# A change to a kernel

A Trainium2 kernel in raw Bass. Each change is traced through the code before it is run; then its result is given, and at the end why.

## The inputs

From the reference program:

~~~python
kernel_name = 'mk_recurrent_d2_jaxref_r8_859c8b'
~~~

The reference program's inputs, by name, type and shape:

~~~text
L0_attn_x: float32 [2, 1024, 256]
L0_attn_Wqk: float32 [256, 256]
L0_attn_bqk: float32 [256]
L0_attn_Wv: float32 [256, 256]
L0_attn_bv: float32 [256]
L0_attn_Wu: float32 [256, 256]
L0_attn_bu: float32 [256]
L0_attn_Wo: float32 [256, 256]
L0_attn_bo: float32 [256]
L0_attn_ln_g: float32 [256]
L0_attn_ln_b: float32 [256]
L0_ffn_norm_w: float32 [256]
L0_ffn_gate_w: float32 [32, 256]
L0_ffn_w13: float32 [32, 256, 256]
L0_ffn_w2: float32 [32, 128, 256]
L0_ffn_shared_gate_w: float32 [256, 128]
L0_ffn_shared_up_w: float32 [256, 128]
L0_ffn_shared_down_w: float32 [128, 256]
L1_attn_W_xproj: float32 [160, 256]
L1_attn_W_dt: float32 [256, 128]
L1_attn_b_dt: float32 [256]
L1_attn_A_log: float32 [256, 16]
L1_attn_D_param: float32 [256]
L1_ffn_sw1: float32 [341, 256]
L1_ffn_sw2: float32 [256, 341]
L1_ffn_sw3: float32 [341, 256]
L1_ffn_ew1: float32 [8, 341, 256]
L1_ffn_ew2: float32 [8, 256, 341]
L1_ffn_ew3: float32 [8, 341, 256]
L1_ffn_wr: float32 [8, 256]
~~~

## The kernel

This version passes the check below. Parts that the changes do not touch are left out, as marked.

~~~python
from contextlib import ExitStack
import concourse.bass as bass
from concourse import mybir
F32 = mybir.dt.float32
BF16 = mybir.dt.bfloat16
I32 = mybir.dt.int32
U32 = mybir.dt.uint32
ALU = mybir.AluOpType
ACT = mybir.ActivationFunctionType
AX_X = mybir.AxisListType.X
P = 128
D = 256
KD = D // P
BATCH, SEQ = 2, 1024
TOK = BATCH * SEQ
NT = TOK // P
# ... lines 17 to 26 left out
EPS_LN = 1e-5
EPS_RMS = 1e-6
# ... lines 29 to 43 left out
def later(t, k):
    assert isinstance(t, int) or t.min_val >= k, (t.min_val, k)
    return not isinstance(t, int) or t >= k
def pipeline(eng, n, unroll, *stages, pause=None):
    peel = 1 if min(lead for lead, _ in stages) >= 0 else 2
    def step(i, c):
        for lead, f in stages:
            if not isinstance(i, int) or 0 <= i + lead < n:
                f(i + lead, (c + lead) % unroll)
    for i in range(-max(lead for lead, _ in stages), peel * unroll):
        step(i, i)
    last = n - unroll
    cut = pause[0] // unroll if pause else peel
    for lo, hi in ((peel, cut), (cut, last // unroll)):
        if hi > lo:
            with eng.Fori(lo, hi, 1) as block:
                for c in range(unroll):
                    step(block * unroll + c, c)
        if pause and lo == peel:
            pause[1]()
    for i in range(last, n - min(lead for lead, _ in stages)):
        step(i, i)
def two_layers(nc, x, w_qvu, b_qvu, w_o, rows4, gate0, moe0, moe1, w_xproj, w_dt, per_channel, wr, out):
# ... lines 67 to 69 left out
    with ExitStack() as ctx:
        def sb(name, shape, dt=F32):
            return ctx.enter_context(nc.sbuf_tensor(name, shape, dt))
        def sem(name):
            return ctx.enter_context(nc.semaphore(name))
        class Area:
            def __init__(self, tensor, at=0):
                self.tensor, self.at = tensor, at
            def take(self, *shape, dt=F32, parts=P):
                n = 1
                for s in shape:
                    n *= s
                floats = n if dt in (F32, I32, U32) else n // 2
                v = self.tensor[0:parts, self.at:self.at + floats]
                self.at += floats
                if dt != F32:
                    v = v.bitcast(dt)
                if len(shape) == 2:
                    v = v.rearrange("p (a b) -> p a b", a=shape[0])
                if len(shape) == 3:
                    v = v.rearrange("p (a b c) -> p a b c", a=shape[0], b=shape[1])
                return v
        W = sb("W", [P, SLOTS0 * WIDTH0])
        X = sb("X", [P, NT, D])
        AR_H = sb("AR_H", [P, NT * D])
        AR_T = sb("AR_T", [P, NT * D])
        AR_U = sb("AR_U", [P, NT * D])
        R = sb("R", [P, 6144])
        H = AR_H[:, :].rearrange("p (t d) -> p t d", t=NT)
        U = AR_U[:, :].rearrange("p (t d) -> p t d", t=NT)
        XT = AR_T[:, :].rearrange("p (k n) -> p k n", k=KD)
        DELTA = AR_H[:, :].rearrange("p (k n) -> p k n", k=KD)
        DU = AR_U[:, :].rearrange("p (k n) -> p k n", k=KD)
        MB_SIZE = 1024 + 512 + 2 * H1P + 2 * 3 * P + 1024
        MB = Area(sb("MB", [P, MB_SIZE]))
        ROWS = MB.take(4, D)
        ROWS_T = MB.take(2, D)
        HID = MB.take(2, H1P)
        HID_T = MB.take(2, 3 * P)
        OUTS = MB.take(4, D)
        MC = Area(MB.tensor)
        DIAG = MC.take(2, K0 * P)
        BASE = MC.take(2, D)
        XN1_S = MC.take(4, D)
        TOP1 = MC.take(NT, 8)
        TOP1_ID = MC.take(NT, 8, dt=U32)
        TOP1_IDF = MC.take(NT, 8)
# ... lines 117 to 123 stand in the diff
        BELOW = CO.take(P, dt=BF16)
        ONES = CO.take(P, dt=BF16)
        PICK = CO.take(2 * N_STATE, dt=BF16)
        IOTA_E = CO.take(E0)
        IOTA_T = CO.take(R0)
        STEPS = CO.take(NT)
        WEIGHT = CO.take(NT, K0)
        SLOT_IN = CO.take(K0, NT, dt=I32)
        SLOT_OUT = CO.take(K0, NT, dt=I32)
        W_AT = CO.take(TILES0 + 4, dt=I32)
        STAT = CO.take(4, 6)
        AGGR = CO.take(4, 2)
        MEAN_VAR = CO.take(NT, 2)
        RSTD = CO.take(NT)
        TOTAL = CO.take(NT)
        RRMS = CO.take(NT)
# ... lines 140 to 150 stand in the diff
        GATE0 = RA.take(KD, E0)
        B_QVU = RA.take(3 * D)
        ROW4 = RA.take(4, D)
        B_O, LN_G, LN_B, NORM_W = (ROW4[:, i, :] for i in range(4))
        TOP = RA.take(NT, 8)
        TOP_ID = RA.take(NT, 8, dt=U32)
        TOP_IDF = RA.take(NT, 8)
        XN_S = RA.take(2, D)
        H_S = RA.take(2, D)
        HT_S = RA.take(2, D)
        SMALL = RA.take(5, E0)
        assert RA.at <= 6144
        RC = Area(R)
        GOT = RC.take(4, K0 + 1, D)
        TANH = RC.take(2, D)
        XT1_S = RC.take(2, D)
        assert RC.at <= 6144
        RS = Area(R)
        C_SB = RS.take(2, SEQ)
        DA = RS.take(2, SEQ)
        Z = RS.take(2, SEQ)
        RD = Area(R)
        DELTA_R = RD.take(TOK)
        BC = RD.take(TOK)
        BC_HI = RD.take(TOK, dt=BF16)
        assert RD.at <= 6144
        WA = Area(W, LATE0 * WIDTH0)
        XT_S = WA.take(2, D)
        PRE = WA.take(2, 3 * D)
        ELU = WA.take(2, D)
        TH = WA.take(2, 2 * D)
        Q_S = WA.take(2, D)
        V_S = WA.take(2, D)
        QT_S = WA.take(2, D)
        Z_S = WA.take(2, D)
# ... lines 186 to 191 stand in the diff
        W_DT = WB.take(D)
        W_XP = WB.take(KD, RANK + 96)
        WR = WB.take(KD, E1)
        BC3 = WB.take(TOK, dt=BF16)
        assert WB.at <= SLOTS0 * WIDTH0
        PS = ctx.enter_context(nc.psum_tensor("PS", [P, 8, 512], F32))
        MIX_BANKS = ({"rows": (0, 5), "up": (1, 2), "hid": 3, "outs": (4, 6)},
                     {"rows": (0, 0), "up": (1, 1), "hid": 3, "outs": (4, 4)})
        O_BANKS = (0, 1, 6, 7)
        SUM_BANK = 2
        Y_BANKS = (0, 1, 6, 7)
        C_BANK, B_BANK = 5, 6
        x_loaded, small_loaded, attn_w_loaded = sem("x_loaded"), sem("small_loaded"), sem("attn_w_loaded")
        w0_loaded, w0_late = sem("w0_loaded"), sem("w0_late")
        zero_ready, zero_filled = sem("zero_ready"), sem("zero_filled")
        consts_ready, consts_cleared = sem("consts_ready"), sem("consts_cleared")
        rows_copied, h_stored = sem("rows_copied"), sem("h_stored")
        v_step = sem("v_step")
        h_ready, turned0, evac0, logits0 = sem("h_ready"), sem("turned0"), sem("evac0"), sem("logits0")
        st_a, st_b, st_c, xn_s_done = sem("st_a"), sem("st_b"), sem("st_c"), sem("xn_s_done")
        class Routing:
            def __init__(self, n):
                self.top, self.top_id = sem(f"top{n}"), sem(f"top_id{n}")
                self.diff, self.exps = sem(f"diff{n}"), sem(f"exps{n}")
                self.mask, self.ranks = sem(f"mask{n}"), sem(f"ranks{n}")
                self.slots, self.experts = sem(f"slots{n}"), sem(f"experts{n}")
                self.scattered = sem(f"scattered{n}")
        r0, r1 = Routing(0), Routing(1)
        xt_staged, qvu_ready, pre_ready, th_ready = sem("xt_staged"), sem("qvu_ready"), sem("pre_ready"), sem("th_ready")
        pre_done, elu_step, qv_ready = sem("pre_done"), sem("elu_step"), sem("qv_ready")
        kv_added, q_turned, qt_saved, kv_ready = sem("kv_added"), sem("q_turned"), sem("qt_saved"), sem("kv_ready")
        qt_staged, o_ready, z_step, z_ready = sem("qt_staged"), sem("o_ready"), sem("z_step"), sem("z_ready")
        z_turned, zt_ready, wo_done, s_ready = sem("z_turned"), sem("zt_ready"), sem("wo_done"), sem("s_ready")
        o_sums, o_stats, o_dev = sem("o_sums"), sem("o_stats"), sem("o_dev")
        class Mixture:
            def __init__(self, n):
# ... lines 228 to 233 left out
                self.half = sem(f"m{n}_half")
# ... lines 235 to 248 left out
                if n == 0:
                    self.base = sem("c0_base")
                    self.xn = sem("c0_xn")
                    self.turned = sem("c0_turned")
                    self.xt = sem("c0_xt")
                    self.logits = sem("c0_logits")
                else:
                    self.y_staged = sem("c1_y_staged")
                    self.y_rows = sem("c1_y_rows")
        c0, c1 = Combine(0), Combine(1)
        w1_loaded, small1_loaded, xn1_stored, out_stored = sem("w1_loaded"), sem("small1_loaded"), sem("xn1_stored"), sem("out_stored")
        xz_ready, dr_ready, bc_copied, bc_step, bc3_ready = sem("xz_ready"), sem("dr_ready"), sem("bc_copied"), sem("bc_step"), sem("bc3_ready")
        dl_psum, dl_exp, dl_max, dl_ln, dl_step, du_ready = sem("dl_psum"), sem("dl_exp"), sem("dl_max"), sem("dl_ln"), sem("dl_step"), sem("du_ready")
        a_exp, a_ready, act_step = sem("a_exp"), sem("a_ready"), sem("act_step")
        c_spread, b_spread, c_copied, da_ready = sem("c_spread"), sem("b_spread"), sem("c_copied"), sem("da_ready")
        bu_ready, scanned, hc_ready, y_added = sem("bu_ready"), sem("scanned"), sem("hc_ready"), sem("y_added")
        block = ctx.enter_context(nc.Block())
        def tiles_of(dram, t, n):
# ... lines 267 to 273 stand in the diff
            sp.dma_start(B_QVU, b_qvu[None, :].broadcast_to([P, 3 * D])).then_inc(attn_w_loaded, 16)
            sp.dma_start(W_O, w_o).then_inc(attn_w_loaded, 16)
            sp.wait_ge(zero_ready, 1)
            for j in range(R0 // 4):
                sp.dma_start(tiles_of(rows0, NT + 4 * j, 4), OUTS).then_inc(zero_filled, 16)
            sp.dma_start(W[:, 0:LATE0 * WIDTH0], moe0[:, 0:LATE0 * WIDTH0]).then_inc(w0_loaded, 16)
            sp.wait_ge(rows_copied, NT)
            sp.dma_start(tiles_of(rows0, 0, NT), H).then_inc(h_stored, 16)
            sp.wait_ge(s_ready, NT)
            def load_w0(first, n):
                at = bass.ds(first * WIDTH0, n * WIDTH0)
                sp.dma_start(W[:, at], moe0[:, at]).then_inc(w0_late, 16)
            def run_mixture(m, rows, outs, tiles, first_ready, routed_ready, between):
                def load(t, c):
                    if later(t, 4):
                        sp.wait_ge(m.turned, t - 2)
                    sp.dma_start(ROWS[:, c:c + 2, :], tiles_of(rows, t, 2)).then_inc(m.loaded[c // 2], 16)
# ... lines 291 to 314 left out
            def combine(c, outs, between):
                for i in range(4):
                    sp.dma_start(GOT[:, i, 0, :], outs[i * P:(i + 1) * P, :]).then_inc(c.shared[i], 16)
                with sp.Fori(1, NT // 4, 1) as b:
                    between(b)
                    for i in range(4):
                        sp.wait_ge(c.acc, 4 * b + (i - 3))
                        sp.dma_start(GOT[:, i, 0, :], outs[bass.ds((4 * b + i) * P, P), :]).then_inc(c.shared[i], 16)
            def load_w1(slot):
                at = bass.ds(slot * WIDTH1, WIDTH1)
                sp.dma_start(W[:, at], moe1[:, at]).then_inc(w1_loaded, 16)
# ... lines 326 to 337 left out
            assert late_slots % 2 == 0
# ... lines 339 to 365 left out
            for g in range(4):
                sp.wait_ge(c1.x, 4 * g + 4)
                sp.dma_start(out[:, 4 * g:4 * g + 4, :], X[:, 4 * g:4 * g + 4, :]).then_inc(out_stored, 16)
            sp.wait_ge(out_stored, 64)
        @block.gpsimd
        def _(pool):
# ... lines 372 to 377 left out
            pool.memset(EPS_COL, EPS_LN)
# ... lines 379 to 400 left out
            pool.iota(STEPS, pattern=[[P, NT]], base=0, channel_multiplier=0,
                      allow_small_or_imprecise_dtypes=True).then_inc(consts_ready, 1)
            def keep_h(t, c):
                pool.wait_ge(h_ready, t + 1)
                pool.wait_ge(consts_ready, 1)
                pool.tensor_copy(H[:, bass.ds(t, 1), :], H_S[:, c:c + 1, :]).then_inc(rows_copied, 1)
            pipeline(pool, NT, 2, (0, keep_h))
            def scatter(src, rows, choices, tiles, done):
                for t in range(NT):
                    for k in range(choices):
                        pool.indirect_dma_start(
                            out=rows, out_offset=bass.IndirectOffsetOnAxis(ap=SLOT_IN[:, k, t:t + 1], axis=0),
# ... lines 413 to 416 left out
            pool.wait_ge(rows_copied, NT)
            scatter(H, rows0, K0, TILES0, r0.scattered)
            def gather(c, outs, choices):
                for t in range(NT):
# ... lines 421 to 423 left out
                    for k in range(choices):
                        pool.indirect_dma_start(
                            out=GOT[:, i, 1 + k, :], out_offset=None, in_=outs,
                            in_offset=bass.IndirectOffsetOnAxis(ap=SLOT_OUT[:, k, t:t + 1], axis=0)).then_inc(c.got[i], 16)
# ... lines 428 to 433 left out
            def times_c(u, c):
                pool.wait_ge(scanned, u + 1)
                pool.wait_ge(c_copied, u + 2 - c % 2)
                pool.tensor_tensor(Z[:, c % 2, :], Z[:, c % 2, :], C_SB[:, c // 2, :], ALU.mult).then_inc(hc_ready, 1)
            pipeline(pool, UNITS, 4, (0, times_c))
# ... lines 439 to 472 left out
        def _(act):
            def save_t(t, c):
                act.wait_ge(turned0, t + 1)
# ... lines 476 to 478 left out
                act.copy(XT[:, :, bass.ds(t * P, P)],
                         PS[:, c, 0:D].rearrange("p (k n) -> p k n", k=KD)).then_inc(evac0, 1)
            pipeline(act, NT, 2, (0, save_t))
# ... lines 482 to 485 left out
            half = NT // BATCH
            def stage_xt(t, c):
                if later(t, 2):
                    act.wait_ge(qvu_ready, t - 1)
                act.wait_ge(evac0, NT)
                act.copy(XT_S[:, c, :].rearrange("p (k n) -> p k n", k=KD),
                         XT[:, :, bass.ds(t * P, P)]).then_inc(xt_staged, 1)
            def tables(t, c):
                act.wait_ge(pre_ready, t + 1)
                if later(t, 2):
                    act.wait_ge(qv_ready, t - 1)
                act.activation(TH[:, c, :], PRE[:, c, D:3 * D], ACT.Tanh, scale=0.5)
                act.activation(ELU[:, c, :], ELU[:, c, :], ACT.Exp).then_inc(th_ready, 1)
            def save_qt(t, c):
                act.wait_ge(q_turned, t + 1)
                act.wait_ge(xt_staged, t + 1)
                act.wait_ge(evac0, NT)
                act.copy(XT[:, :, bass.ds(t * P, P)],
# ... lines 504 to 510 stand in the diff
                act.wait_ge(qt_saved, NT)
                act.copy(QT_S[:, c % 2, :].rearrange("p (k n) -> p k n", k=KD),
                         XT[:, :, bass.ds(t * P, P)]).then_inc(qt_staged, 1)
            def copy_zt(t, c):
                act.wait_ge(z_turned, t + 1)
                if later(t, 2):
                    act.wait_ge(wo_done, t - 1)
                act.copy(ZT_S[:, c % 2, :], PS[:, 2 + c % 2, 0:D]).then_inc(zt_ready, 1)
            def deviation(t, c):
                act.wait_ge(o_stats, t + 1)
                act.activation(STAT[:, 2 + c % 2, 2:3], STAT[:, 2 + c % 2, 1:2], ACT.Sqrt, bias=EPS_COL).then_inc(o_dev, 1)
            pipeline(act, NT, 4, (3, stage_qt), (1, deviation), (0, copy_zt))
            rows_t, tanh, hid_t = mixture_scalar(act, m0, I0, 1, P)
            pipeline(act, TILES0, UNROLL, (2, rows_t), (1, tanh), (0, hid_t))
            def tanh_acc(cm, t, c):
                act.wait_ge(cm.acc, t + 1)
                if later(t, 2):
                    act.wait_ge(cm.x, t - 1)
                act.activation(TANH[:, c % 2, :], PS[:, SUM_BANK + c, 0:D], ACT.Tanh, scale=0.5).then_inc(cm.tanh, 1)
            def diagonals(cm, m, t, i, choices, tiles):
                act.wait_ge(consts_ready, 1)
# ... lines 532 to 538 left out
            def save_xt1(t, i):
# ... lines 540 to 543 left out
                act.copy(XT[:, :, bass.ds(t * P, P)],
                         PS[:, i, 0:D].rearrange("p (k n) -> p k n", k=KD)).then_inc(c0.xt, 1)
            pipeline(act, NT, 4, (2, lambda t, c: diagonals(c0, m0, t, c % 2, K0, TILES0)),
# ... lines 547 to 572 left out
            def decay(u, c):
# ... lines 574 to 578 left out
                act.activation(DA[:, c % 2, :], DELTA[:, c % 2, (c // 2) * SEQ:(c // 2 + 1) * SEQ], ACT.Exp,
                               scale=A_NEG[:, c % 2, bass.ds(n, 1)]).then_inc(da_ready, 1)
            rows_t, tanh, hid_t = mixture_scalar(act, m1, H1P, 3, HB)
            copy_outs = mixture_outs(act, m1)
            pipeline(act, TILES1, UNROLL, (2, rows_t), (1, decay), (1, tanh), (0, hid_t), (2, copy_c), (-1, copy_outs))
# ... lines 584 to 586 left out
            def stage_y(t, i):
# ... lines 588 to 590 left out
                act.copy(XT1_S[:, i, :].rearrange("p (k n) -> p k n", k=KD),
                         XT[:, :, bass.ds(t * P, P)]).then_inc(c1.y_staged, 1)
            pipeline(act, NT, 4, (2, lambda t, c: diagonals(c1, m1, t, c % 2, K1, TILES1)),
                     (2, lambda t, c: stage_y(t, c % 2)), (0, lambda t, c: tanh_acc(c1, t, c)))
        def mixture_vector(dve, m, up, scale_cols):
            bank = MIX_BANKS[m is m1]
            def gate(t, c):
                dve.wait_ge(m.tanh, t + 1)
                hid = HID[:, c % 2, 0:scale_cols]
                dve.scalar_tensor_tensor(out=hid, in0=hid, scalar=1.0, in1=PS[:, bank["up"][c % 2], 0:scale_cols],
                                         op0=ALU.add, op1=ALU.mult).then_inc(m.half, 1)
                dve.wait_ge(m.half, t + 1)
                dve.tensor_tensor(hid, hid, up(c), ALU.mult).then_inc(m.gated, 1)
            return gate
        @block.vector
        def _(dve):
            steps = [0]
            def link(ins):
# ... lines 609 to 616 stand in the diff
                    n[0] += 1
                    ins.then_inc(sem, 1)
                    dve.wait_ge(consts_ready, 1)
                    dve.wait_ge(sem, start + n[0])
                return then, n
            def rsqrt(then, y, v, tmp):
                then(dve.tensor_scalar(y.bitcast(I32), v.bitcast(I32), 1, None, ALU.logical_shift_right))
                then(dve.tensor_scalar(y.bitcast(I32), y.bitcast(I32), -1.0, float(0x5f3759df), ALU.mult, ALU.add))
                for _ in range(3):
                    then(dve.tensor_tensor(tmp, y, y, ALU.mult))
                    then(dve.tensor_tensor(tmp, tmp, v, ALU.mult))
                    then(dve.tensor_scalar(tmp, tmp, -0.5, 1.5, ALU.mult, ALU.add))
# ... lines 629 to 667 stand in the diff
                def pick(t):
                    dve.max(top[:, t, :], logits[:, t * experts:(t + 1) * experts]).then_inc(r.top, 1)
                    dve.wait_ge(r.top, t + 1)
                    dve.max_index(top_id[:, t, :], top[:, t, :],
                                  logits[:, t * experts:(t + 1) * experts]).then_inc(r.top_id, 1)
                for t in range(NT):
                    pick(t)
                dve.wait_ge(r.top_id, NT)
                a = Area(*area)
                chosen = a.take(choices, NT, experts)
                slot = a.take(NT, experts)
                cut = a.take(NT, experts)
                mask = cut.rearrange("p t e -> p (t e)")[:, 0:NT * experts // 2].bitcast(BF16)
                w = WEIGHT[:, :, 0:choices]
                dve.tensor_tensor(w, top[:, :, 0:choices], top[:, :, 0:1].broadcast_to([P, NT, choices]),
                                  ALU.subtract).then_inc(r.diff, 1)
                link(dve.tensor_copy(top_idf, top_id))
# ... lines 685 to 687 left out
                link(last)
                mask3 = mask.rearrange("p (t e) -> p t e", e=experts)
                if choices == 4:
                    dve.tensor_tensor(slot, chosen[:, 0, :, :], chosen[:, 1, :, :], ALU.add)
                    last = dve.tensor_tensor(cut, chosen[:, 2, :, :], chosen[:, 3, :, :], ALU.add)
                    link(last)
                    link(dve.tensor_tensor(slot, slot, cut, ALU.add))
                    dve.tensor_copy(mask3, slot).then_inc(r.mask, 1)
                else:
                    dve.tensor_tensor(mask3, chosen[:, 0, :, :], chosen[:, 1, :, :], ALU.add).then_inc(r.mask, 1)
                dve.wait_ge(r.exps, 1)
                total = small[:, 0, 0:NT] if experts >= NT else TOTAL
                link(dve.tensor_reduce(total, w, AX_X, ALU.add))
                link(dve.reciprocal(total, total))
                link(dve.tensor_scalar(total, total, 0.5, None, ALU.mult))
                link(dve.tensor_tensor(w, w, total[:, :, None].broadcast_to([P, NT, choices]), ALU.mult))
# ... lines 704 to 706 left out
                link(dve.tensor_scalar(counts, count, float(cap), None, ALU.min))
                above = slot.rearrange("p t e -> p (t e)")[:, 0:experts * most].rearrange("p (e m) -> p e m", m=most)
                link(dve.tensor_tensor(above, counts[:, :, None].broadcast_to([P, experts, most]),
                                       STEPS[:, None, 0:most].broadcast_to([P, experts, most]), ALU.is_gt))
                link(dve.tensor_reduce(tiles, above, AX_X, ALU.add))
                link(dve.memset(ones, 1.0))
                link(dve.tensor_tensor_scan(ends, ones, tiles, 0.0, ALU.mult, ALU.add))
                link(dve.tensor_tensor(start, ends, tiles, ALU.subtract))
                link(dve.tensor_scalar(start, start, float(P), float(TOK), ALU.mult, ALU.add))
                rank3 = rank.rearrange("p (t e) -> p t e", e=experts)
                if cap < TOK:
                    link(dve.tensor_scalar(cut, rank3, float(cap - 1), DROPPED, ALU.is_gt, ALU.mult))
                    link(dve.scalar_tensor_tensor(out=slot, in0=rank3, scalar=float(cap - 1), in1=cut,
                                                  op0=ALU.min, op1=ALU.add))
                    link(dve.tensor_tensor(slot, slot, start[:, None, :].broadcast_to([P, NT, experts]), ALU.add))
                else:
                    link(dve.tensor_tensor(slot, rank3, start[:, None, :].broadcast_to([P, NT, experts]), ALU.add))
                for k in range(choices):
                    last = dve.tensor_tensor(chosen[:, k, :, :], chosen[:, k, :, :], slot, ALU.mult)
                link(last)
# ... lines 727 to 729 left out
                link(dve.tensor_reduce(mine, chosen, AX_X, ALU.add))
                if cap < TOK:
                    dve.tensor_scalar(over, mine, DROPPED, -DROPPED, ALU.is_ge, ALU.mult)
                    link(dve.tensor_copy(SLOT_IN[:, 0:choices, :], mine))
                    link(dve.tensor_tensor(mine, mine, over, ALU.add))
                    link(dve.tensor_copy(SLOT_OUT[:, 0:choices, :], mine))
                else:
                    dve.tensor_copy(SLOT_IN[:, 0:choices, :], mine)
                    link(dve.tensor_copy(SLOT_OUT[:, 0:choices, :], mine))
                b = Area(*area)
# ... lines 740 to 744 left out
                link(dve.tensor_reduce(which, past, AX_X, ALU.add))
                link(dve.tensor_scalar(which, which, float(experts - 1), 1.0, ALU.min, ALU.add))
                dve.tensor_scalar(W_AT[0:1, 1 + NT:1 + NT + routed], which, float(width), None, ALU.mult).then_inc(r.experts, 1)
            dve.wait_ge(consts_ready, 1)
            routing(r0, PS[:, 7, :], logits0, E0, K0, CAP0, R0, TOP, TOP_ID, TOP_IDF, SMALL, (W, RT0),
                    PS[:, 6, :], PS[:, 5, 0:E0], WIDTH0)
            dve.wait_ge(attn_w_loaded, 48)
            dve.wait_ge(r0.experts, 1)
            def bias_qvu(t, c):
                dve.wait_ge(qvu_ready, t + 1)
                if later(t, 2):
                    dve.wait_ge(qv_ready, t - 1)
                for lo, hi, bank in ((0, 2 * D, 0), (2 * D, 3 * D, 1)):
                    last = dve.tensor_tensor(PRE[:, c, lo:hi], PS[:, 2 * c + bank, 0:hi - lo], B_QVU[:, lo:hi], ALU.add)
                last.then_inc(pre_done, 1)
                dve.wait_ge(pre_done, t + 1)
                dve.tensor_scalar(ELU[:, c, :], PRE[:, c, 0:D], 0.0, None, ALU.min).then_inc(pre_ready, 1)
            def make_qvu(t, c):
                dve.wait_ge(th_ready, t + 1)
                if later(t, 2):
                    dve.wait_ge(kv_added, t - 1)
                dve.scalar_tensor_tensor(out=Q_S[:, c, :], in0=PRE[:, c, 0:D], scalar=0.0, in1=ELU[:, c, :],
                                         op0=ALU.max, op1=ALU.add).then_inc(elu_step, 1)
                dve.scalar_tensor_tensor(out=V_S[:, c, :], in0=TH[:, c, 0:D], scalar=1.0, in1=PRE[:, c, D:2 * D],
                                         op0=ALU.add, op1=ALU.mult)
                dve.scalar_tensor_tensor(out=U[:, t, :], in0=TH[:, c, D:2 * D], scalar=1.0, in1=PRE[:, c, 2 * D:3 * D],
                                         op0=ALU.add, op1=ALU.mult)
                dve.wait_ge(elu_step, t + 1)
                dve.tensor_scalar(Q_S[:, c, :], Q_S[:, c, :], -1.0, None, ALU.add).then_inc(qv_ready, 1)
                if isinstance(t, int) and t % (NT // BATCH) == NT // BATCH - 1:
                    keep_heads(t // (NT // BATCH))
            def keep_heads(b):
                dve.wait_ge(kv_added, (b + 1) * NT // BATCH)
                for k in range(KD):
                    last = dve.tensor_tensor(KV[:, b * KD + k, :], PS[:, 4 + k, 0:P], BLOCKS, ALU.mult)
                last.then_inc(kv_ready, 1)
# ... lines 781 to 787 stand in the diff
                if later(t, 2):
                    dve.wait_ge(z_turned, t - 1)
                dve.scalar_tensor_tensor(out=Z_S[:, c % 2, :], in0=PS[:, O_BANKS[c], 0:D], scalar=STAT[:, 2 + c % 2, 0:1],
                                         in1=LN_G, op0=ALU.subtract, op1=ALU.mult).then_inc(z_step, 1)
            def sums_o(t, c):
                dve.wait_ge(o_ready, t + 1)
                dve.bn_stats(STAT[:, c % 2, :], PS[:, O_BANKS[c], 0:D]).then_inc(o_sums, 1)
            def scale(t, c):
                dve.wait_ge(z_step, 3 * t + 2)
                dve.scalar_tensor_tensor(out=Z_S[:, c % 2, :], in0=Z_S[:, c % 2, :], scalar=STAT[:, 2 + c % 2, 2:3],
                                         in1=LN_B, op0=ALU.mult, op1=ALU.add).then_inc(z_step, 1)
            def stats_o(t, c):
                dve.wait_ge(consts_ready, 1)
                dve.wait_ge(o_sums, t + 1)
                dve.bn_aggr(STAT[:, 2 + c % 2, 0:2], STAT[:, c % 2, :]).then_inc(o_stats, 1)
            def times_u(t, c):
                dve.wait_ge(z_step, 3 * t + 3)
                dve.scalar_tensor_tensor(out=Z_S[:, c % 2, :], in0=Z_S[:, c % 2, :], scalar=0.5, in1=U[:, t, :],
                                         op0=ALU.mult, op1=ALU.mult).then_inc(z_ready, 1)
            def make_s(t, c):
                dve.wait_ge(wo_done, t + 1)
                dve.wait_ge(z_ready, t + 1)
                dve.tensor_tensor(U[:, t, :], PS[:, 4 + c % 2, 0:D], B_O, ALU.add).then_inc(s_ready, 1)
            pipeline(dve, NT, 4, (0, centre), (1, sums_o), (0, scale), (1, stats_o), (0, times_u), (-2, make_s))
# ... lines 812 to 814 left out
            pipeline(dve, TILES0, UNROLL, (1, gate), (-1, copy_outs))
            xn_again = sem("xn_again")
            def base0(t, c):
# ... lines 818 to 822 left out
                dve.tensor_scalar(BASE[:, c % 2, :], X[:, t, :], MEAN_VAR[:, t, 0:1], RSTD[:, bass.ds(t, 1)],
                                  ALU.subtract, ALU.mult).then_inc(xn_again, 1)
                dve.wait_ge(c0.shared[c], 4 * t - 4 * c + 16)
                dve.wait_ge(xn_again, t + 1)
                dve.scalar_tensor_tensor(out=BASE[:, c % 2, :], in0=GOT[:, c, 0, :], scalar=0.5, in1=BASE[:, c % 2, :],
                                         op0=ALU.mult, op1=ALU.add).then_inc(c0.base, 1)
            gated, sg_done = sem("gated"), sem("sg_done")
            def new_x(cm, t, c, s, gated, sg_done):
                i = c % 2
                dve.wait_ge(cm.tanh, t + 1)
                dve.scalar_tensor_tensor(out=TANH[:, i, :], in0=TANH[:, i, :], scalar=1.0, in1=PS[:, SUM_BANK + c, 0:D],
                                         op0=ALU.add, op1=ALU.mult).then_inc(gated, 1)
# ... lines 835 to 837 left out
                dve.scalar_tensor_tensor(out=X[:, t, :], in0=TANH[:, i, :], scalar=0.5, in1=X[:, t, :],
                                         op0=ALU.mult, op1=ALU.add).then_inc(cm.x, 1)
            xn1_made, n1, n1_sums = sem("xn1_made"), sem("n1"), sem("n1_sums")
            GROUP_STEPS = 1 + 1 + 14 + 1
            def norm1(t, i):
                if i % 4 != 3:
                    return
                first = t - 3
                then, n = chain(n1, first // 4 * GROUP_STEPS)
                dve.wait_ge(consts_ready, 1)
                dve.wait_ge(c0.x, t + 1)
                for j in range(4):
                    last = dve.bn_stats(STAT[:, j, :], X[:, first + j, :])
                last.then_inc(n1_sums, 4)
                dve.wait_ge(consts_ready, 1)
                dve.wait_ge(n1_sums, t + 1)
                for j in range(4):
# ... lines 855 to 863 stand in the diff
                    if later(u, 4):
                        dve.wait_ge(c0.turned, u - 3)
                    else:
                        dve.wait_ge(m0.down, TILES0)
                        dve.wait_ge(m0.stored[0], 4 * TILES0)
                    dve.tensor_scalar(XN1_S[:, j, :], X[:, u, :], MEAN_VAR[:, u, 0:1], RSTD[:, bass.ds(u, 1)],
                                      ALU.subtract, ALU.mult).then_inc(xn1_made, 1)
                    dve.wait_ge(xn1_made, u + 1)
                    move(XN1[:, u, :], XN1_S[:, j, :]).then_inc(c0.xn, 1)
            pipeline(dve, NT, 4, (2, base0),
                     (0, lambda t, c: new_x(c0, t, c, lambda t, c: dve.tensor_tensor(
                         TANH[:, c % 2, :], TANH[:, c % 2, :], U[:, t, :], ALU.mult), gated, sg_done)),
                     (0, norm1))
            dve.wait_ge(a_exp, 1)
            dve.tensor_scalar(A_NEG, A_NEG, -1.0, None, ALU.mult).then_inc(a_ready, 1)
            routing(r1, PS[:, 7, :], c0.logits, E1, K1, TOK, R1, TOP1, TOP1_ID, TOP1_IDF, SMALL1, (MB.tensor, RT1),
                    PS[:, 6, 0:NT * E1], PS[:, 5, 0:E1], WIDTH1)
            for q in range(3):
                if q == 0:
                    dve.wait_ge(dr_ready, 4)
                link(dve.tensor_copy(BC_HI[0:96, :], BC[0:96, :]))
                part = BC3[32 * q:32 * q + 32, :]
                ins = dve.tensor_copy(part, BC_HI[32 * q:32 * q + 32, :])
                if q < 2:
                    link(dve.tensor_tensor(BC[0:96, :], BC[0:96, :], BC_HI[0:96, :], ALU.subtract))
                else:
                    ins.then_inc(bc3_ready, 1)
            for k in range(KD):
                for j in range(4):
                    n = 4 * k + j
                    dve.wait_ge(dl_psum, n + 1)
                    dve.tensor_scalar(DELTA[:, k, 512 * j:512 * j + 512], PS[:, 4 + n % 4, :], B_DT[:, k:k + 1], 0.0,
                                      ALU.add, ALU.max).then_inc(dl_max, 1)
            for k in range(KD):
                dve.wait_ge(dl_exp, 4 * (k + 1))
                dve.tensor_scalar(DU[:, k, :], DU[:, k, :], 1.0, None, ALU.add).then_inc(dl_step, 1)
            for k in range(KD):
                dve.wait_ge(dl_ln, k + 1)
                link(dve.tensor_tensor(DELTA[:, k, :], DELTA[:, k, :], DU[:, k, :], ALU.add))
                link(dve.tensor_tensor(DU[:, k, :], DELTA[:, k, :], XT[:, k, :], ALU.mult))
                ins = dve.tensor_scalar(XT[:, k, :], XT[:, k, :], D_SKIP[:, k:k + 1], None, ALU.mult)
            ins.then_inc(du_ready, 1)
            dve.wait_ge(du_ready, 1)
            def input_b(u, c):
# ... lines 908 to 911 left out
                dve.tensor_tensor(Z[:, c % 2, :].rearrange("p (a b) -> p a b", a=2),
                                  DU[:, c % 2, lo:lo + SEQ].rearrange("p (a b) -> p a b", a=2),
                                  PS[:, B_BANK:B_BANK + 2, :], ALU.mult).then_inc(bu_ready, 1)
            def scan(u, c):
                dve.wait_ge(da_ready, u + 1)
                dve.wait_ge(bu_ready, u + 1)
                dve.tensor_tensor_scan(Z[:, c % 2, :], DA[:, c % 2, :], Z[:, c % 2, :], 0.0,
                                       ALU.mult, ALU.add).then_inc(scanned, 1)
            def add_y(u, c):
# ... lines 921 to 924 left out
                dve.tensor_tensor(y, y, Z[:, c % 2, :], ALU.add).then_inc(y_added, 1)
            gate = mixture_vector(dve, m1, lambda c: PS[:, 2, 0:H1P], H1P)
            pipeline(dve, TILES1, UNROLL, (-2, add_y), (0, input_b), (0, scan), (1, gate))
# ... lines 928 to 934 left out
            def s1(t, c):
                dve.wait_ge(c1.y_rows, t + 1)
                return dve.tensor_tensor(TANH[:, c % 2, :], TANH[:, c % 2, :], PS[:, Y_BANKS[c], 0:D], ALU.mult)
            pipeline(dve, NT, 4, (0, lambda t, c: new_x(c1, t, c, s1, gated1, sg1_done)))
        def mixture_tensor(pe, m, hidden, blocks, part, width, banks):
# ... lines 940 to 949 left out
            at = {}
            def load(first, n):
                return nc.values_load_multi_w_load_instructions(
                    W_AT[0:1, bass.ds(first + 1, n)], engines=[mybir.EngineType.PE], min_val=0,
                    max_val=(slots - 1) * width, skip_runtime_bounds_check_because="VectorE keeps the table in range")[1]
            def table(t, c):
                if not isinstance(t, int) and c == 0:
                    at.clear()
                    for j, value in enumerate(load(t - 1, UNROLL + 2)):
                        at[j - 1] = value
            def offset(t, step):
                if not isinstance(t, int):
                    return at[step]
                if t not in at:
                    n = min(UNROLL, (TILES0 if m is m0 else TILES1) - t)
                    for j, value in enumerate(load(t, n)):
                        at[t + j] = value
                return at[t]
            def up(t, c):
                e = offset(t, c or UNROLL)
                pe.wait_ge(m.rows_t, t + 1)
                if m is m0:
                    if later(t, 2):
                        pe.wait_ge(m.gated, t - 1)
                    for k in range(KD):
                        last = pe.matmul(PS[:, 1 + c % 2, 0:2 * hidden], ROWS_T[:, c % 2, k * P:(k + 1) * P],
                                         W[:, bass.ds(e + 2 * k * hidden, 2 * hidden)], start=(k == 0), stop=(k == KD - 1))
                else:
                    if later(t, 1):
                        pe.wait_ge(m.gated, t)
                    for half in range(2):
                        for k in range(KD):
                            last = pe.matmul(PS[:, 1 + half, 0:hidden], ROWS_T[:, c % 2, k * P:(k + 1) * P],
                                             W[:, bass.ds(e + (2 * k + half) * hidden, hidden)],
# ... lines 984 to 992 left out
            def down(t, c):
# ... lines 994 to 997 left out
                for k in range(blocks):
                    last = pe.matmul(PS[:, bank["outs"][c % 2], 0:D], HID_T[0:part, c % 2, k * P:(k + 1) * P],
                                     W[0:part, bass.ds(e + KD * 2 * hidden + k * D, D)],
# ... lines 1001 to 1004 left out
        def _(pe):
            pe.wait_ge(consts_ready, 1)
            def turn0(t, c):
                pe.wait_ge(h_ready, t + 1)
                if later(t, 2):
                    pe.wait_ge(evac0, t - 1)
                for i, rows in enumerate((XN_S, H_S)):
# ... lines 1012 to 1014 left out
                last.then_inc(turned0, 1)
            def logits(t, c):
                pe.wait_ge(evac0, t + 1)
                for k in range(KD):
                    last = pe.matmul(PS[:, 7, bass.ds(t * E0, E0)], HT_S[:, c, k * P:(k + 1) * P], GATE0[:, k, :],
                                     start=(k == 0), stop=(k == KD - 1))
                last.then_inc(logits0, 1)
            pe.wait_ge(small_loaded, 32)
            pipeline(pe, NT, 2, (1, turn0), (0, logits))
            def ranks(r, area, experts, choices, rank, count):
                a = Area(*area)
# ... lines 1026 to 1039 left out
            pe.wait_ge(attn_w_loaded, 48)
# ... lines 1041 to 1050 left out
            half = NT // BATCH
            def add_kv(t, c):
# ... lines 1053 to 1057 left out
                if isinstance(t, int) and t == half:
# ... lines 1059 to 1062 left out
                for k in range(KD):
                    last = pe.matmul(PS[:, 4 + k, 0:P], Q_S[:, c, k * P:(k + 1) * P], V_S[:, c, k * P:(k + 1) * P],
                                     start=(isinstance(t, int) and t % half == 0),
                                     stop=(isinstance(t, int) and t % half == half - 1), skip_group_check=True)
                last.then_inc(kv_added, 1)
            for b in range(BATCH):
                pipeline(pe, half, 2, (2, lambda t, c: qvu(t + b * half, c)), (0, lambda t, c: add_kv(t + b * half, c)))
            pe.wait_ge(kv_ready, 2)
            def out_heads(t, c):
# ... lines 1072 to 1074 left out
                for k in range(KD):
                    last = pe.matmul(PS[:, O_BANKS[c], k * P:(k + 1) * P], QT_S[:, c % 2, k * P:(k + 1) * P],
                                     KV[:, t // half * KD + k, :], start=True, stop=True)
# ... lines 1078 to 1093 left out
            pipeline(pe, NT, 4, (2, out_heads), (0, turn_z), (-1, out_proj))
# ... lines 1095 to 1100 left out
            pipeline(pe, TILES0, UNROLL, (0, table), (2, turn), (1, up), (0, turn_hidden), (-1, down),
# ... lines 1102 to 1128 left out
            def logits1(t, c):
                pe.wait_ge(c0.xt, t + 1)
                for k in range(KD):
                    last = pe.matmul(PS[:, 7, bass.ds(t * E1, E1)], XT1_S[:, c % 2, k * P:(k + 1) * P], WR[:, k, :],
                                     start=(k == 0), stop=(k == KD - 1))
                last.then_inc(c0.logits, 1)
            pipeline(pe, NT, 4, (0, lambda t, c: sum_rows(c0, t, c, K0)), (-4, turn1), (-5, logits1))
# ... lines 1136 to 1160 left out
            def spread(row, part, bank):
                return pe.matmul(PS[:, bank, :], PICK[0:96, bass.ds(row, 1)].broadcast_to([96, P]),
# ... lines 1163 to 1176 left out
            pipeline(pe, TILES1, UNROLL, (0, table), (2, turn), (1, up), (1, spread_b), (0, turn_hidden), (2, spread_c),
# ... lines 1178 to 1189 left out
            pipeline(pe, NT, 4, (1, turn_y), (0, lambda t, c: sum_rows(c1, t, c, K1)))
# ... lines 1191 to 1240 left out
~~~

## The check

Each version is built for the chip and then run in the instruction-level simulator with its race detector on. The run must end, and the outputs must be finite and agree with the reference within bounds. A version can fail by a data race, a semaphore race, a deadlock, NaN or inf, wrong values, a read of memory that it has not written, or a refusal by the build. The simulator fills memory that was never written with NaN and refuses most reads of bytes that still belong to an earlier tile. The race detector takes semaphore waits and drains, with what follows from them, as order. Queue order serves between TensorE's matmuls and transposes, except in the row-tile case below; on another engine it does not order a compute instruction's write after an earlier compute instruction's read, whatever the distance. It also counts as data races, when nothing orders them, two engines on one PSUM bank and 32-partition quadrant, reads included; two matmuls from different row tiles of one tiling mode into one bank and quadrant; and two Pool instructions in which different Q7 cores both read or both write the same 16 partitions, the cores being counted from each operand's start partition. A wait on an engine's compute instruction covers its earlier compute instructions. Most reads of SBUF or PSUM bytes last written under another tensor's name are refused, padding included.

## Change 1, to the kernel above

~~~diff
--- before.py
+++ after.py
@@ -117,7 +117,8 @@
         SMALL1 = MC.take(5, E1)
         RT1 = MC.at
         assert RT1 + 4 * NT * E1 <= MB_SIZE
-        CO = Area(sb("CO", [P, 1138 + P]))
+        CO_SIZE = 1266
+        CO = Area(sb("CO", [P, CO_SIZE]))
         IDENT = CO.take(P)
         HALF = CO.take(P)
         BLOCKS = CO.take(P)
@@ -140,11 +141,11 @@
         A_NEG = CO.take(KD, N_STATE)
         B_DT = CO.take(KD)
         D_SKIP = CO.take(KD)
-        VARS = CO.take(2, 4)
-        ROOTS = CO.take(2, 4)
-        PRODS = CO.take(2, 4)
+        VARS = CO.take(4)
+        ROOTS = CO.take(4)
+        PRODS = CO.take(4)
         EPS_COL = CO.take(1)
-        assert CO.at <= 1138 + P
+        assert CO.at <= CO_SIZE
         RA = Area(R)
         W_QVU = RA.take(KD, 3 * D)
         W_O = RA.take(KD, D)
@@ -186,6 +187,10 @@
         ZT_S = WA.take(2, D)
         KV = WA.take(BATCH * KD, P)
         RT0 = WA.at
+        STATS_X = WA.take(NT, 6)
+        VARS_X = WA.take(2, NT)
+        ROOTS_X = WA.take(2, NT)
+        PRODS_X = WA.take(2, NT)
         assert RT0 + R0 * (E0 + 1) <= SLOTS0 * WIDTH0
         WB = Area(W, SLOTS1 * WIDTH1)
         XN1 = WB.take(NT, D)
@@ -267,7 +272,8 @@
             return dram[bass.ds(t * P, n * P), :].rearrange("(j p) d -> p j d", p=P)
         @block.sync
         def _(sp):
-            sp.dma_start(X[:, :, :], x).then_inc(x_loaded, 16)
+            for g in range(4):
+                sp.dma_start(X[:, 4 * g:4 * g + 4, :], x[:, 4 * g:4 * g + 4, :]).then_inc(x_loaded, 16)
             sp.dma_start(ROW4, rows4[None, :, :].broadcast_to([P, 4, D])).then_inc(small_loaded, 16)
             sp.dma_start(GATE0, gate0).then_inc(small_loaded, 16)
             sp.dma_start(W_QVU, w_qvu).then_inc(attn_w_loaded, 16)
@@ -504,7 +510,7 @@
                          PS[:, 6 + c, 0:D].rearrange("p (k n) -> p k n", k=KD)).then_inc(qt_saved, 1)
             for b in range(BATCH):
                 pipeline(act, half, 2, (2, lambda t, c: stage_xt(t + b * half, c)),
-                         (1, lambda t, c: tables(t + b * half, c)), (0, lambda t, c: save_qt(t + b * half, c)))
+                         (0, lambda t, c: save_qt(t + b * half, c)), (2, lambda t, c: tables(t + b * half, c)))
             def stage_qt(t, c):
                 if later(t, 2):
                     act.wait_ge(o_ready, t - 1)
@@ -609,8 +615,6 @@
                 steps[0] += 1
                 ins.then_inc(v_step, 1)
                 dve.wait_ge(v_step, steps[0])
-            dve.wait_ge(x_loaded, 16)
-            dve.wait_ge(small_loaded, 32)
             def chain(sem, start):
                 n = [0]
                 def then(ins):
@@ -629,39 +633,35 @@
                     then(dve.tensor_tensor(y, y, tmp, ALU.mult))
             def move(out, src):
                 return dve.tensor_scalar(out, src, 1.0, None, ALU.mult)
-            NORM_STEPS = 19
-            def norms(g, c):
-                four = bass.ds(4 * g, 4)
-                then, n = chain(st_c, NORM_STEPS * g)
-                for j in range(4):
-                    dve.bn_stats(STAT[:, j, :], X[:, 4 * g + j, :]).then_inc(st_a, 1)
-                dve.wait_ge(consts_ready, 1)
-                dve.wait_ge(st_a, 4 * g + 4)
-                for j in range(4):
-                    dve.bn_aggr(AGGR[:, j, :], STAT[:, j, :]).then_inc(st_b, 1)
-                dve.wait_ge(st_b, 4 * g + 4)
-                move(MEAN_VAR[:, four, :], AGGR)
-                var = AGGR[:, :, 1]
-                then(dve.tensor_scalar(VARS[:, 0, :], var, EPS_LN, None, ALU.add))
-                then(dve.reciprocal(PRODS[:, 0, :], VARS[:, 0, :]))
-                then(dve.tensor_tensor(VARS[:, 1, :], PRODS[:, 0, :], var, ALU.mult))
-                then(dve.tensor_scalar(VARS[:, 1, :], VARS[:, 1, :], EPS_RMS, None, ALU.add))
-                rsqrt(then, ROOTS, VARS, PRODS)
-                move(RSTD[:, four], ROOTS[:, 0, :])
-                then(move(RRMS[:, four], ROOTS[:, 1, :]))
-                assert n[0] == NORM_STEPS
-                for j in range(4):
-                    t = 4 * g + j
-                    if later(t, 2):
-                        dve.wait_ge(turned0, t - 1)
-                        dve.wait_ge(rows_copied, t - 1)
-                    dve.tensor_scalar(XN_S[:, j % 2, :], X[:, t, :], MEAN_VAR[:, t, 0:1], RSTD[:, bass.ds(t, 1)],
-                                      ALU.subtract, ALU.mult).then_inc(xn_s_done, 1)
-                    dve.wait_ge(xn_s_done, t + 1)
-                    dve.scalar_tensor_tensor(out=H_S[:, j % 2, :], in0=XN_S[:, j % 2, :], scalar=RRMS[:, bass.ds(t, 1)],
-                                             in1=NORM_W, op0=ALU.mult, op1=ALU.mult).then_inc(h_ready, 1)
-            for g in range(NT // 4):
-                norms(g, 0)
+            for t in range(NT):
+                if t % 4 == 0:
+                    dve.wait_ge(x_loaded, 16 * (t // 4 + 1))
+                dve.bn_stats(STATS_X[:, t, :], X[:, t, :]).then_inc(st_a, 1)
+            for t in range(NT):
+                dve.wait_ge(st_a, t + 1)
+                last = dve.bn_aggr(MEAN_VAR[:, t, :], STATS_X[:, t, :])
+            link(last)
+            var = MEAN_VAR[:, :, 1]
+            link(dve.tensor_scalar(VARS_X[:, 0, :], var, EPS_LN, None, ALU.add))
+            link(dve.reciprocal(PRODS_X[:, 0, :], VARS_X[:, 0, :]))
+            link(dve.tensor_tensor(VARS_X[:, 1, :], PRODS_X[:, 0, :], var, ALU.mult))
+            link(dve.tensor_scalar(VARS_X[:, 1, :], VARS_X[:, 1, :], EPS_RMS, None, ALU.add))
+            rsqrt(link, ROOTS_X, VARS_X, PRODS_X)
+            dve.tensor_copy(RSTD, ROOTS_X[:, 0, :])
+            link(dve.tensor_copy(RRMS, ROOTS_X[:, 1, :]))
+            dve.wait_ge(small_loaded, 32)
+            def rows_xn(t, c):
+                if later(t, 2):
+                    dve.wait_ge(turned0, t - 1)
+                dve.tensor_scalar(XN_S[:, c, :], X[:, t, :], MEAN_VAR[:, t, 0:1], RSTD[:, bass.ds(t, 1)],
+                                  ALU.subtract, ALU.mult).then_inc(xn_s_done, 1)
+            def rows_h(t, c):
+                if later(t, 2):
+                    dve.wait_ge(rows_copied, t - 1)
+                dve.wait_ge(xn_s_done, t + 1)
+                dve.scalar_tensor_tensor(out=H_S[:, c, :], in0=XN_S[:, c, :], scalar=RRMS[:, bass.ds(t, 1)],
+                                         in1=NORM_W, op0=ALU.mult, op1=ALU.mult).then_inc(h_ready, 1)
+            pipeline(dve, NT, 2, (1, rows_xn), (0, rows_h))
             def routing(r, logits, logits_ready, experts, choices, cap, routed, top, top_id, top_idf, small, area,
                         rank, count, width):
                 dve.wait_ge(logits_ready, NT)
@@ -781,7 +781,7 @@
             half = NT // BATCH
             for b in range(BATCH):
                 pipeline(dve, half, 2, (0, lambda t, c: make_qvu(t + b * half, c)),
-                         (1, lambda t, c: bias_qvu(t + b * half, c)))
+                         (2, lambda t, c: bias_qvu(t + b * half, c)))
             def centre(t, c):
                 dve.wait_ge(o_dev, t + 1)
                 dve.reciprocal(STAT[:, 2 + c % 2, 2:3], STAT[:, 2 + c % 2, 2:3]).then_inc(z_step, 1)
@@ -855,9 +855,9 @@
                     last = dve.bn_aggr(AGGR[:, j, :], STAT[:, j, :])
                 then(last)
                 move(MEAN_VAR[:, bass.ds(first, 4), :], AGGR)
-                then(dve.tensor_scalar(VARS[:, 0, :], AGGR[:, :, 1], EPS_LN, None, ALU.add))
-                rsqrt(then, ROOTS[:, 0, :], VARS[:, 0, :], PRODS[:, 0, :])
-                then(move(RSTD[:, bass.ds(first, 4)], ROOTS[:, 0, :]))
+                then(dve.tensor_scalar(VARS, AGGR[:, :, 1], EPS_LN, None, ALU.add))
+                rsqrt(then, ROOTS, VARS, PRODS)
+                then(move(RSTD[:, bass.ds(first, 4)], ROOTS))
                 assert n[0] == GROUP_STEPS
                 for j in range(4):
                     u = first + j
~~~

### Trace

**Step 1. The diff, hunk by hunk.**
- CO: the size becomes the name `CO_SIZE = 1266`, the same number as 1138 + 128.
- VARS, ROOTS, PRODS: each shrinks from `take(2, 4)` to `take(4)`, 12 floats less in total.
- WA: STATS_X, VARS_X, ROOTS_X, PRODS_X are taken in W after RT0.
- sp: the X load becomes four DMAs of 4 tiles, each adding 16 to `x_loaded`.
- act: in the qvu pipeline, `tables` moves from lead 1 to lead 2 and stands after `save_qt`.
- dve: the opening waits on `x_loaded` 16 and `small_loaded` 32 go.
- dve: `norms` is replaced by an all-tile statistics pass, linked batch arithmetic and a pipeline of `rows_xn` and `rows_h`. It touches st_a, v_step, xn_s_done, h_ready, turned0, rows_copied.
- dve: `bias_qvu` moves from lead 1 to lead 2 (PRE, ELU, pre_done, pre_ready).
- `norm1`: uses the flat VARS, ROOTS, PRODS.

**Step 2. CO and the small tiles.** 1138 + 128 = 1266, and the takes shrink, so `assert CO.at <= CO_SIZE` still holds. In `norm1`, `AGGR[:, :, 1]` is [P, 4] and VARS is [P, 4]. `rsqrt` only bitcasts to I32 and works elementwise, so 2-D views are legal. Its 14 steps are 2 + 3 × 4, and 1 + 1 + 14 + 1 = 17 is unchanged.

**Step 3. New space in W.** STATS_X takes 16 × 6 = 96 floats and the other three 32 each, 192 in all, from RT0. `routing(r0, ..., (W, RT0), ...)` writes the same floats through `chosen`. Does any DVE write there overtake an earlier read? STATS_X is last read by the bn_aggr instructions, and `link(last)` waits for the last of them. ROOTS_X is last read by the two `tensor_copy` instructions, and the second is linked, which covers the first. The VARS_X and PRODS_X uses are each linked. The SP load that starts early covers only `0:LATE0 * WIDTH0`, and WA begins beyond that. The overlay closes.

**Step 4. Loading X.** SP issues, with no wait between them:
`for g in range(4): sp.dma_start(X[:, 4 * g:4 * g + 4, :], ...).then_inc(x_loaded, 16)`.
DVE does `if t % 4 == 0: dve.wait_ge(x_loaded, 16 * (t // 4 + 1))`, so it waits for 16, 32, 48 and 64. Does a value of 16 prove that group 0 landed? All four DMAs can be in flight together, 64 increments in total. The Trainium skill on DMA says that each transfer's semaphore is fed by up to 16 engines finishing independently, and that two DMAs in flight sharing one semaphore can let an intermediate threshold pass before the earlier one has fully landed.
- t = 0, wait 16: 15 engines of DMA 0 and one engine of DMA 1 can meet it, with some partitions of X[:, 0:4, :] missing.
- t = 4, wait 32: increments of DMAs 2 and 3 can stand in for those of 0 or 1.
- t = 8, wait 48: the same, with DMA 3.
- t = 12, wait 64: the total, which is unambiguous.

Could a line order the four DMAs? The first `sp.wait_ge` in the printed queue is `zero_ready`, after all of them. Nothing on DVE separates them either. The old code had one DMA and one wait of 16, which was exact. The three intermediate waits can be met by different increments, and `bn_stats` of tiles 0 to 11 rests on them. This is a fault on the printed lines.

The neighbouring shared counters differ. `small_loaded` is waited at 32, its total over two DMAs, and `attn_w_loaded` at 48, the total of three. `c.shared[i]` and `m.loaded[c // 2]` are split by slot.

**Step 5. Statistics arithmetic.** `st_a` is waited at t + 1 before each bn_aggr, which covers STATS_X[:, t]. MEAN_VAR is complete after the first link. The old `consts_ready` waits are gone here. AGGR, RSTD and MEAN_VAR are not constants built by the printed pool lines. Pool lines 379 to 400 are left out, so whether one clears these bytes is not visible. `dve.wait_ge(consts_ready, 1)` does remain before the first routing.

**Step 6. Waits lost with `norms`.** `small_loaded` 32 now precedes the pipeline that reads NORM_W. In the new pipeline, i = -1 gives rows_xn(0), and i = 0 gives rows_xn(1), rows_h(0).
- rows_xn(2) writes XN_S slot 0, which PE read in turn0(0) and DVE read in rows_h(0). Its wait is `turned0 >= 1`. turn0(0) waits `h_ready >= 1`, so rows_h(0) finished too.
- rows_h(2) writes H_S slot 0. Its readers were turn0(0), covered by the wait in rows_xn(2), and keep_h(0), covered by `rows_copied >= 1`.
- Middle trip i = 8: rows_xn(9) waits `turned0 >= 8`, needing turn0(7) and therefore h_ready 8 from rows_h(7), issued the trip before. No cycle exists.
- Last, i = 15: rows_h(15) waits xn_s_done 16, reached by rows_xn(15) at i = 14.

The Fori runs over blocks 1 to 6, so i is at least 2 and `later(t, 2)` accepts both stages.

**Step 7. The qvu pipelines.** DVE step i runs make_qvu(i), then bias_qvu(i + 2), in the same slot. The bias stage waits `qv_ready >= i + 1`, which is make_qvu(i) complete, so PRE and ELU are free. ACT step i runs stage_xt(i + 2), save_qt(i), tables(i + 2).
- Start: tables(0) and tables(1) run at i = -2 and -1, so save_qt(0) finds th_ready 1 already given.
- Does save_qt(i) block something it needs? q_turned i + 1 comes from add_kv(i), after PE's qvu(i + 2), which needs stage_xt(i + 2), already issued. PE's lead for qvu was already 2. Its inner waits in lines 1041 to 1050 are left out.
- tables(i + 2) waits qv_ready i + 1, so the old TH slot has been consumed.
- End of batch 0: keep_heads(0) waits kv_added 8, which add_kv(7) gives after make_qvu(7). ACT has issued tables(7) by step 5.

In the Fori, i is at most 5 and i + 2 at most 7, inside half = 8. No deadlock appears.

**Step 8. Weighing.** The reordering, the overlay in W and the two-slot XN_S and H_S pipeline all close on printed lines. The shared `x_loaded` does not: waits of 16, 32 and 48 stand over four unordered DMAs. The same looseness implies a possible data race on X, but the ambiguous wait is the root and stands on every schedule, so a semaphore race is expected to be reported first. The remaining doubt is how the detector treats increments from one SP queue.

Verdict before the run: it fails with a semaphore race (chance of passing: 10 in 100).

### Result

The version failed with a semaphore race.

~~~text
SemaphoreRace: DVE (I-2667) waits for semaphore $100 x_loaded >= 16, which can be met by SP (I-52) (incremented it to 16) and also by SP (I-55) (incremented it to 64): on hardware the wait may pass after either.
~~~

## Trying a fix

Step 4 found this fault: DVE's wait for x_loaded >= 16 is the t = 0 wait. SP I-52, reaching 16, and SP I-55, reaching 64, are two of four unordered loads. The waits of 32 and 48 share the slip; each load must follow the increments counted before it.

~~~diff
--- before.py
+++ after.py
@@ -274,4 +274,6 @@
         def _(sp):
             for g in range(4):
+                if g:
+                    sp.wait_ge(x_loaded, 16 * g)
                 sp.dma_start(X[:, 4 * g:4 * g + 4, :], x[:, 4 * g:4 * g + 4, :]).then_inc(x_loaded, 16)
             sp.dma_start(ROW4, rows4[None, :, :].broadcast_to([P, 4, D])).then_inc(small_loaded, 16)
~~~

SP now waits for 16, 32 and 48 before loads 1, 2 and 3, so every later increment follows those that the matching DVE wait counts. No semaphore or memory is added, and the new waits need only SP's own earlier DMAs, so no cycle arises. The four loads no longer overlap one another, but statistics can still start by group. The remaining risk is a second fault in the reordered qvu stages or against left-out lines. Chance of passing: 82 in 100.

The patched version passed the check.

The pass confirms the order at all three partial waits: each SP wait holds the next load until the counts of 16, 32 and 48 are complete. The patch cures the fault but adds more order than needed, since the loads no longer overlap and SP's later DMAs queue behind three waits. The cause's "each load must follow" is too strong: a semaphore per load would also do. The pass settles nothing about the chip.

## Why change 1 failed

The deciding rule is on the Trainium skill's DMA page: a shared semaphore can reach a threshold on a later DMA's early engine completions. An increment that a wait does not count is safe once it is ordered after those counted. Before the change, one DMA and one wait at its full 16 protected X. That page records stale partitions on trn2 from this pattern, so `bn_stats` could read parts of X that have not landed. This kernel on a chip: not run.

The trace in hindsight. The forecast before the first run was right, and step 4 decided it: the waits at 16, 32 and 48 were ambiguous and 64 was exact. The message confirms it at the first wait. Step 5 left open whether pool lines 379 to 400 clear the bytes it writes, and step 7 left PE's inner waits in lines 1041 to 1050 unseen. The patched version keeps both parts, so its pass settles them for the check. Step 8's doubt about increments from one SP queue is settled: queue order did not excuse them. The possible data race on X that it named goes with the same repair.

To carry over. When one DMA is split into several issued without waits between them, check that every wait on their shared semaphore is at the full total; a wait for one part needs a semaphore of its own, or the later parts must be issued after the counted increments have arrived.
